# A change to a kernel

A Trainium2 kernel in raw Bass. Each change is traced through the code before it is run; then its result is given, and at the end why.

## The inputs

From the reference program:

~~~python
kernel_name = 'mk_vit_tower_cls_d2_tok_img1024_r4_d69e80'
~~~

The reference program's inputs, by name, type and shape:

~~~text
x: float32 [8, 512, 256, 4]
cls_tok: float32 [1, 1, 256]
L0_tok_weight: float32 [256, 4]
L0_tok_weighted_sum: float32 [256, 256]
L0_attn_sf_w: float32 [256, 256]
L0_attn_sf_b: float32 [256]
L0_attn_mask: float32 [256, 256]
L0_attn_wq: float32 [256, 256]
L0_attn_bq: float32 [256]
L0_attn_wk: float32 [256, 256]
L0_attn_bk: float32 [256]
L0_attn_wv: float32 [256, 256]
L0_attn_bv: float32 [256]
L0_attn_wo: float32 [256, 256]
L0_attn_bo: float32 [256]
L0_attn_ff1_w: float32 [1024, 256]
L0_attn_ff1_b: float32 [1024]
L0_attn_ff2_w: float32 [256, 1024]
L0_attn_ff2_b: float32 [256]
L0_attn_g1: float32 [256]
L0_attn_b1: float32 [256]
L0_attn_g2: float32 [256]
L0_attn_b2: float32 [256]
L0_attn_g3: float32 [256]
L0_attn_b3: float32 [256]
L0_ffn_w_gate: float32 [704, 256]
L0_ffn_w_up: float32 [704, 256]
L0_ffn_w_down: float32 [256, 704]
L1_attn_w_in: float32 [1024, 256]
L1_attn_b_in: float32 [1024]
L1_attn_w_conv: float32 [512, 1, 4]
L1_attn_b_conv: float32 [512]
L1_attn_w_xproj: float32 [32, 512]
L1_attn_w_dt: float32 [16, 512]
L1_attn_b_dt: float32 [16]
L1_attn_w_out: float32 [256, 512]
L1_ffn_W_qkv: float32 [256, 768]
L1_ffn_b_qkv: float32 [768]
L1_ffn_W_gate: float32 [256, 8]
L1_ffn_b_gate: float32 [8]
L1_ffn_W_experts: float32 [8, 256, 256]
L1_ffn_b_experts: float32 [8, 256]
~~~

## The kernel

This version passes the check below. Parts that the changes do not touch are left out, as marked.

~~~python
import concourse.bass as bass
from concourse import mybir
from contextlib import ExitStack
import numpy as np
FP32 = mybir.dt.float32
BF16 = mybir.dt.bfloat16
U32 = mybir.dt.uint32
ALU = mybir.AluOpType
ACT = mybir.ActivationFunctionType
AX = mybir.AxisListType.X
P = 128
B, S, D, DP1 = 8, 512, 256, 4
KD = D // P
NH, HD = 16, 16
# ... lines 15 to 18 left out
E = 8
TB = S // P
# ... lines 21 to 43 left out
def past(eng, sem, value):
    if not isinstance(value, int) or value > 0:
        eng.wait_ge(sem, value)
class Chain:
    def __init__(self, eng, sem, base=0):
        self.eng, self.sem, self.base, self.n = eng, sem, base, 0
# ... lines 50 to 61 left out
    def sb(self, name, shape, dt=FP32):
        return self.ctx.enter_context(self.nc.sbuf_tensor(f"{self.name}_{name}", shape, dt))
    def sem(self, name):
        self.used.append(self.nc.alloc_semaphore(f"{self.name}_{name}"))
        return self.used[-1]
# ... lines 67 to 74 left out
def col(env, name, k=0):
# ... lines 76 to 79 left out
        self.region, self.sem, self.at, self.loads = region, sem, 0, []
# ... lines 81 to 110 left out
def pass_constants(nc, env, io):
    a = Area(nc, "const")
    with a.ctx:
# ... lines 114 to 117 left out
        def _(sp):
# ... lines 119 to 121 left out
            sp.dma_start(env.h[0:B, 0, :], io["cls_tok"][0].to_broadcast([B, D])).then_inc(s_in, 16)
# ... lines 123 to 136 left out
def pass_tokens(nc, env, io):
    a = Area(nc, "tok")
    KT = DP1 * KD
    ps = env.ps
    with a.ctx:
# ... lines 142 to 163 left out
        def _(sp):
            load_weight(sp, wsT[:, :, :], io["wsT"], s_w)
            sp.dma_start(wd[:, :, :], io["wdT"].rearrange("d o -> (d o)").rearrange("(a n) -> a n", a=1)
                         .to_broadcast([P, DP1 * D]).rearrange("p (d o) -> p d o", d=DP1)).then_inc(s_w, 16)
# ... lines 168 to 171 left out
            for s, u, n in looped_tiles(sp):
                if known(s) == 0:
                    continue
                for half, used in enumerate((s_tok0, s_tok)):
                    if known(s) >= 3:
                        sp.wait_ge(used, s - 2)
                    ks = slice(half * KT // 2, (half + 1) * KT // 2)
                    sp.dma_start(xin[:, u, ks, :], io["xk"][s - 1, :, ks, :]).then_inc(s_xin[2 * half + u], 16)
# ... lines 180 to 255 left out
        def _(dve):
# ... lines 257 to 271 left out
            for s, u, n in looped_tiles(dve, 5):
# ... lines 273 to 282 left out
                nc.vector.tensor_scalar(x0[:, u, :], env.h[:, s, :], mv[:, u, 0:1], rs[:, u, 0:1],
                                        ALU.subtract, ALU.mult).then_inc(s_x0, 1)
# ... lines 285 to 290 left out
class Norm:
    def __init__(self, nc, env, a):
        self.nc, self.env = nc, env
# ... lines 294 to 301 left out
        nc, env = self.nc, self.env
# ... lines 303 to 309 left out
        nc, env = self.nc, self.env
# ... lines 311 to 314 left out
    def apply(self, dve, src, s, u, s_T):
# ... lines 316 to 318 left out
        self.nc.vector.tensor_scalar(self.z[:, u, :], src, self.mv[:, u, 0:1], self.rs[:, u:u + 1],
                                     ALU.subtract, ALU.mult).then_inc(self.s_z, 1)
QK_W = 4 * P
SLOTS = 6
RUNS = ((0, 3), (3, 2), (5, 1))
HG = 4
NG = NH // HG
HALF = NH // 2
# ... lines 327 to 330 left out
def load_stacks(sp, io, m, b, qs, ks, sem, runs=RUNS):
    for at, n in runs:
        rows = slice(0, 2 * HD * n, 2) if at == 0 else slice(2 * HD * (at - 3) + 1, 2 * HD * (at - 3 + n), 2)
# ... lines 334 to 337 left out
def pass_qkv(nc, env, io):
    a = Area(nc, "qkv")
    ps = env.ps
    with a.ctx:
# ... lines 342 to 355 left out
        s_took = a.sem("took")
# ... lines 357 to 471 left out
        def _(act):
# ... lines 473 to 498 left out
            def take_class(b):
# ... lines 500 to 503 left out
                nc.scalar.activation(cls_p[:, b % 2, 0, :], ps[0:NH, 6 + b % 2, :], ACT.Relu).then_inc(s_cls, 1)
# ... lines 505 to 513 left out
        def _(pool):
# ... lines 515 to 518 left out
            def class_value():
# ... lines 520 to 522 left out
                pool.sem_inc(s_took, 1)
                ch.link(nc.gpsimd.tensor_copy(v0p[:, 0, :], row))
                pool.sem_inc(s_took, 1)
                ch.link(nc.gpsimd.tensor_tensor(v0r[:, :], row, v0p[:, 0, :], ALU.subtract))
                pool.sem_inc(s_took, 1)
                ch.link(nc.gpsimd.tensor_copy(v0p[:, 1, :], v0r[:, :]))
                pool.sem_inc(s_took, 1)
                nc.gpsimd.tensor_tensor(v0p[:, 2, :], v0r[:, :], v0p[:, 1, :], ALU.subtract).then_inc(s_v0p, 1)
                pool.wait_ge(s_v0p, 1)
                pool.sem_inc(s_took, 1)
# ... lines 533 to 542 left out
        def _(dve):
# ... lines 544 to 559 left out
            def split(s, u):
                dve.wait_ge(s_p0, s + 1)
                past(dve, s_p2, s - 1)
                nc.vector.tensor_tensor(by_block(rest[:, u, :]), by_block(qkf[:, u, :]), part_of(parts, u, 0), ALU.subtract).then_inc(s_rest, 1)
# ... lines 564 to 573 left out
            def class_part(b, i):
# ... lines 575 to 580 left out
                if i == 0:
                    nc.vector.tensor_tensor(rest_c, whole, part[:, 0, :], ALU.subtract).then_inc(c_cls, 1)
                elif i == 1:
                    nc.vector.tensor_copy(part[:, 1, :], rest_c).then_inc(c_cls, 1)
                else:
                    nc.vector.tensor_tensor(part[:, 2, :], rest_c, part[:, 1, :], ALU.subtract).then_inc(s_clsp, 1)
# ... lines 587 to 613 left out
        self.qs, self.ks = (area.sb(f"{m}{n}", [HD * SLOTS, HALF, S], BF16) for m in ("qs", "ks"))
# ... lines 615 to 619 left out
        at, f = self.n * HALF * (HD + 1), HALF * (HD + 1)
        sp.dma_start(self.v[:, :, :], io["v_all"][bass.ds(1 + TB * b, TB), :, at:at + f].rearrange("n p f -> p n f"))\
            .then_inc(self.s_values, 16)
class Causal:
    def __init__(self, nc):
        self.area = Area(nc, "first")
        self.s_stacks, self.s_values, self.s_cls = (self.area.sems(n, 2) for n in ("stacks", "values", "cls"))
        self.s_const = self.area.sem("const")
    def reserve(self):
        self.first = Half(self.area, 0, self.s_stacks[0], self.s_values[0])
# ... lines 630 to 635 left out
        for at, n in runs:
# ... lines 637 to 643 left out
        for at, n in RUNS:
# ... lines 645 to 648 left out
def pass_causal(nc, env, io):
    a = Area(nc, "causal")
    ps = env.ps
    R = HD * SLOTS
    with a.ctx:
# ... lines 654 to 665 left out
        s_sc, s_relu, s_p = (a.sems(n, HG) for n in ("sc", "relu", "p"))
        s_pv, s_ctxs, s_t, s_o, c_dve = (a.sem(n) for n in ("pv", "ctxs", "t", "o", "c_dve"))
        block = a.block()
        STEPS = NG * TB
        def bank_of(q, j):
            return BANKS[(HG * q + j) % len(BANKS)]
        def weighed(j, kt):
            at = kt * S - kt * (kt - 1) // 2 * P
            return w[:, j, at:at + S - kt * P]
        @block.sync
        def _(sp):
# ... lines 677 to 680 left out
            for b in range(1, B):
                if b >= 2:
                    sp.wait_ge(s_pv, STEPS * (b - 2) + TB * (NG - 1) + 1)
                ahead.load_class(sp, io, b)
                for half in range(2):
                    sp.wait_ge(s_sc[HG - 1], STEPS * (b - 1) + STEPS // 2 * (half + 1))
                    halves[half].load_stacks(sp, io, b)
                    sp.wait_ge(s_pv, STEPS * (b - 1) + STEPS // 2 * (half + 1))
                    halves[half].load_values(sp, io, b)
        @block.tensor
        def _(pe):
# ... lines 692 to 697 left out
            def scores(b, g, kt):
# ... lines 699 to 702 left out
                for j in range(HG):
                    last_q, last_j = divmod(HG * q + j - len(BANKS), HG)
                    past(pe, s_p[last_j] if last_j % 2 else s_relu[last_j], last_q + 1)
                    nc.tensor.matmul(ps[:, bank_of(q, j), kt * P:S], halves[half].ks[:, hh + j, kt * P:(kt + 1) * P],
                                     halves[half].qs[:, hh + j, kt * P:S], start=True, stop=True).then_inc(s_sc[j], 1)
# ... lines 708 to 716 left out
            def values(b, g, kt):
                q = STEPS * b + TB * g + kt
                half, hh = g // 2, HG * (g % 2)
                bank = 4 + g % 2
                for j in range(HG):
                    pe.wait_ge(s_p[j], q + 1)
                    last = nc.tensor.matmul(ps[2 * HD * j:2 * HD * j + HD + 1, bank, kt * P:S],
                                            halves[half].v[:, kt, (hh + j) * (HD + 1):(hh + j + 1) * (HD + 1)],
                                            weighed(j, kt), start=False, stop=(kt == TB - 1),
                                            skip_group_check=True, tile_position=(0, 2 * HD * j))
                last.then_inc(s_pv, 1)
# ... lines 728 to 753 left out
        def _(act):
            def weigh(b, g, kt):
                q = STEPS * b + TB * g + kt
                for j in (0, 2):
                    act.wait_ge(s_sc[j], q + 1)
                    past(act, s_pv, q - TB + 1)
                    nc.scalar.activation(weighed(j, kt), ps[:, bank_of(q, j), kt * P:S], ACT.Relu).then_inc(s_relu[j], 1)
            def take(b, g):
                n = NG * b + g
                act.wait_ge(s_pv, TB * (n + 1))
# ... lines 764 to 774 left out
        def _(pool):
            pool.wait_ge(s_const, CONSTS)
            for b in range(0, B):
                for g in range(NG):
                    for kt in range(TB):
                        for j in (0, 2):
                            pool.wait_ge(s_relu[j], STEPS * b + TB * g + kt + 1)
                            nc.gpsimd.tensor_tensor(weighed(j, kt)[:, 0:P], weighed(j, kt)[:, 0:P], causal[:, 0:P],
                                                    ALU.mult).then_inc(s_p[j], 1)
        @block.vector
        def _(dve):
# ... lines 786 to 788 left out
            dve.sem_inc(s_prod, 1)
# ... lines 790 to 795 left out
            def weigh(b, g, kt):
                q = STEPS * b + TB * g + kt
                for j in (1, 3):
                    dve.wait_ge(s_sc[j], q + 1)
                    past(dve, s_pv, q - TB + 1)
                    nc.vector.scalar_tensor_tensor(weighed(j, kt), ps[:, bank_of(q, j), kt * P:S], 0.0,
                                                   causal[:, 0:S - kt * P], ALU.max, ALU.mult).then_inc(s_p[j], 1)
            def divide(b, g):
# ... lines 804 to 811 left out
                nc.vector.tensor_tensor(o.rearrange("p t (j d) -> p t j d", d=HD), sums[:, :, :, 0:HD],
                                        den[:, 1, :, :].rearrange("p t (j a) -> p t j a", a=1)
                                        .to_broadcast([P, TB, HG, HD]), ALU.mult).then_inc(s_o, 1)
# ... lines 815 to 839 left out
def round_blocks(nc, rows, done):
    for q in rows:
        q.ch.did(nc.vector.tensor_reduce(q.top, q.x_blocks, AX, ALU.max, apply_absolute_value=True))
# ... lines 843 to 863 left out
    for q, sem in zip(rows, done):
        q.ch.wait()
        nc.vector.tensor_tensor(q.val, q.val, q.spacing, ALU.subtract).then_inc(sem, 1)
# ... lines 867 to 879 left out
        q.ch.did(nc.vector.tensor_reduce(q.top, q.x_blocks, AX, ALU.max, apply_absolute_value=True))
# ... lines 881 to 889 left out
    for q, sem in zip(rows, masked):
        q.ch.wait()
        nc.vector.tensor_scalar(q.spacing.bitcast(U32), q.val.bitcast(U32), 0x7F800000, None, ALU.bitwise_and).then_inc(sem, 1)
def snap_blocks(dve, nc, rows, gaps, done):
    for q, (sem, value) in zip(rows, gaps):
        dve.wait_ge(sem, value)
        q.ch.did(nc.vector.scalar_tensor_tensor(q.val, q.gap, MAGIC, q.val, ALU.add, ALU.add))
    for q, sem in zip(rows, done):
        q.ch.wait()
        nc.vector.scalar_tensor_tensor(q.val, q.val, MAGIC, q.gap, ALU.subtract, ALU.subtract).then_inc(sem, 1)
# ... lines 900 to 902 left out
    ps = env.ps
# ... lines 904 to 1063 left out
def pass_fp4(nc, env, io):
    a = Area(nc, "fp4")
    ps = env.ps
    GW = I4 // 2
    T_Z, G0, U0, T_H, DN = 0, 1, 3, 5, 7
    with a.ctx:
# ... lines 1070 to 1098 left out
        def _(sp):
# ... lines 1100 to 1105 left out
            for i in range(3):
                sp.dma_start(runs[:, i * n:(i + 1) * n, :], zero.to_broadcast([P, n, BLANK * D])).then_inc(env.s_blank_z, 16)
# ... lines 1108 to 1246 left out
        def _(dve):
# ... lines 1248 to 1270 left out
            for s, u, n in tiles():
# ... lines 1272 to 1277 left out
                qs, masked, gaps, done = zip(*rows)
# ... lines 1279 to 1295 left out
def pass_ssm_in(nc, env, io):
    a = Area(nc, "ssm")
    ps = env.ps
    X0, Z16, T0, PR = 0, 4, 5, 7
    H = DC - 1
    with a.ctx:
# ... lines 1302 to 1355 left out
        def _(pe):
            pre.wait(pe)
            def turn(b):
                w = width(b)
                for t in range(1 if w == B else TB):
                    s = 0 if w == B else 1 + TB * b + t
                    bank = T0 if w == B else T0 + (1 + t) % 2
# ... lines 1363 to 1403 left out
        def _(act):
            pre.wait(act)
            def take_zT(b):
                n = b + 1
                w = width(b)
                for t in range(1 if w == B else TB):
                    s = 0 if w == B else 1 + TB * b + t
                    bank = T0 if w == B else T0 + (1 + t) % 2
# ... lines 1412 to 1462 left out
        def _(dve):
# ... lines 1464 to 1500 left out
            dve.sem_inc(s_xb0, 1)
# ... lines 1502 to 1515 left out
def pass_experts(nc, env, io):
    a = Area(nc, "moe")
    ps = env.ps
# ... lines 1519 to 1525 left out
    with a.ctx:
# ... lines 1527 to 1537 left out
        w_b = flat_x[:, 6 * S * 2:6 * S * 2 + B * D].rearrange("p (b d) -> p b d", b=B)
# ... lines 1539 to 1564 left out
        after = room.rearrange("p a t -> p (a t)")[0:1, 0:2 * NSLOT * E].rearrange("p (n j e) -> p n j e", n=2, e=E)
# ... lines 1566 to 1585 left out
        s_u, s_e, s_l, s_m, s_a, s_ys, s_y0, s_h0, s_mm, s_h, c_dve = (
            a.sem(n) for n in ("u", "e", "l", "m", "a", "ysc", "y0s", "h0", "mm", "h", "c_dve"))
# ... lines 1588 to 1590 left out
        s_T, s_zT, s_g, s_mx, s_ex, s_qk, s_v, s_p0, s_rest, s_p1, s_p2, s_va = (
            a.sem(n) for n in ("T", "zTs", "gs", "mx", "exs", "qk", "vs", "p0", "rests", "p1", "p2", "va"))
# ... lines 1593 to 1611 left out
        def _(sp):
# ... lines 1613 to 1640 left out
            for j in range(NSLOT):
# ... lines 1642 to 1649 left out
                sp.dma_start(zs[j % NY], io["sorted"][bass.ds(row, P), :]).then_inc(s_zs[j % NY], 16)
            for j in range(NSLOT - LAST, NSLOT):
                row = sp.value_load(slot_row[0:1, j:j + 1], min_val=0, max_val=ROWS - P)
                sp.wait_ge(s_y, j + 1)
                sp.dma_start(io["sorted"][bass.ds(row, P), :], y[j % NY]).then_inc(s_last, 16)
# ... lines 1655 to 1660 left out
        def _(pe):
# ... lines 1662 to 1671 left out
            def carry(p):
# ... lines 1673 to 1679 left out
                last.then_inc(s_mm, 1)
# ... lines 1681 to 1806 left out
        def _(act):
# ... lines 1808 to 1812 left out
            nc.scalar.activation(t[:, EX, :], t[:, ABS, :], ACT.Exp, scale=-1.0).then_inc(s_e, 1)
# ... lines 1814 to 1816 left out
            nc.scalar.activation(t[:, AA, :], t[:, M, :], ACT.Exp, scale=-1.0).then_inc(s_a, 1)
# ... lines 1818 to 1861 left out
            act.wait_ge(s_mx, 1)
            nc.scalar.activation(ex[:, :, :], ex[:, :, :], ACT.Exp).then_inc(s_ex, 1)
            act.wait_ge(s_slots, 1)
            for j in range(NSLOT):
                e = act.value_load(slot_e[0:1, j:j + 1], min_val=0, max_val=E - 1)
                past(act, s_dM, j - NW + 1)
                nc.scalar.copy(w_now[:, j % NW, :, :].rearrange("p k d -> p (k d)"),
                               we[:, bass.ds(e, 1), :].rearrange("p a f -> p (a f)")).then_inc(s_dW, 1)
        @block.gpsimd
        def _(pool):
            nc.gpsimd.memset(no[:, :], 0.0)
            def deviation(p):
# ... lines 1874 to 1880 left out
                nc.gpsimd.tensor_tensor(nm[:, u, 0:w], no[:, :].to_broadcast([P, w]), nm[:, u, 0:w], ALU.subtract).then_inc(s_rs, 1)
# ... lines 1882 to 1904 left out
            for j in range(NSLOT - LAST):
                row = pool.value_load(slot_row[0:1, j:j + 1], min_val=0, max_val=ROWS - P)
                pool.wait_ge(s_y, j + 1)
                nc.gpsimd.dma_start(io["sorted"][bass.ds(row, P), :], y[j % NY]).then_inc(s_yout[j % NY], 16)
# ... lines 1909 to 1911 left out
        def _(dve):
# ... lines 1913 to 1949 left out
            def carried(p):
                dve.wait_ge(s_mm, p + 1)
# ... lines 1952 to 1998 left out
            def keep_class():
                dve.wait_ge(s_q0, 1)
                nc.vector.tensor_tensor(env.qk0[:, :, :], ps[:, QK[0], :].rearrange("p (n t) -> p n t", t=P)[:, :, 0:B],
                                        bias_4[:, :].rearrange("p (n a) -> p n a", a=1).to_broadcast([P, 4, B]), ALU.add)\
                    .then_inc(s_kq0, 1)
                dve.wait_ge(s_kq0, 1)
                for k in range(KD):
                    for w in range(2):
                        last = nc.vector.tensor_tensor(
                            kq[:, k, w, :, :], env.head_mask[:, k, :].rearrange("p (a h) -> p a h", a=1).to_broadcast([P, B, NH]),
                            env.qk0[:, 2 - 2 * w + k, :].rearrange("p (b a) -> p b a", a=1).to_broadcast([P, B, NH]), ALU.mult)
# ... lines 2010 to 2015 left out
            def slots():
# ... lines 2017 to 2019 left out
                ch.link(nc.vector.tensor_tensor(n, ps[0:1, CN, 0:E], base[0:1, :], ALU.subtract))
                ch.link(nc.vector.tensor_tensor(full[:, :, :], n.rearrange("p (e a) -> p e a", a=1).to_broadcast([1, E, NT]),
                                                steps[0:1, :].rearrange("p (a i) -> p a i", a=1).to_broadcast([1, E, NT]),
                                                ALU.is_gt))
                ch.link(nc.vector.tensor_reduce(t, full[:, :, :], AX, ALU.add))
                ch.link(nc.vector.tensor_tensor(order[:, :, :], t.rearrange("p (a e) -> p a e", a=1).to_broadcast([1, E, E]),
                                                upto[0:1, :].rearrange("p (i e) -> p i e", i=E), ALU.mult))
                ch.link(nc.vector.tensor_reduce(last, order[:, :, :], AX, ALU.add))
                ch.link(nc.vector.tensor_tensor(after[:, 0, :, :],
                                                number[0:1, :].rearrange("p (j a) -> p j a", a=1).to_broadcast([1, NSLOT, E]),
                                                last.rearrange("p (a e) -> p a e", a=1).to_broadcast([1, NSLOT, E]), ALU.is_ge))
                ch.did(nc.vector.tensor_reduce(slot_f[:, 0, :], after[:, 0, :, :], AX, ALU.add))
                ch.link(nc.vector.tensor_tensor(after[:, 1, :, :], after[:, 0, :, :],
                                                t.rearrange("p (a e) -> p a e", a=1).to_broadcast([1, NSLOT, E]), ALU.mult))
                ch.link(nc.vector.tensor_reduce(slot_f[:, 1, :], after[:, 1, :, :], AX, ALU.add))
                ch.did(nc.vector.tensor_scalar(slot_e[:, :], slot_f[:, 0, :], float(E - 1), None, ALU.min))
                ch.link(nc.vector.scalar_tensor_tensor(slot_f[:, 2, :], slot_f[:, 0, :], float(CAP // P), slot_f[:, 1, :],
                                                       ALU.mult, ALU.subtract))
# ... lines 2038 to 2040 left out
            def weigh():
                nc.vector.tensor_tensor(ex[:, :, :], top[:, :, :], top[:, :, 0:1].to_broadcast([P, NT, E]), ALU.subtract).then_inc(s_mx, 1)
                ch = Chain(dve, s_n, 1)
                dve.wait_ge(s_ex, 1)
                ch.link(nc.vector.tensor_reduce(total[:, :], ex[:, :, :], AX, ALU.add))
                ch.link(nc.vector.reciprocal(share[:, :], total[:, :]))
                nc.vector.tensor_tensor(gates[:, :, :], ex[:, :, 0:2],
                                        share[:, :].rearrange("p (s a) -> p s a", a=1).to_broadcast([P, NT, 2]), ALU.mult)
# ... lines 2049 to 2052 left out
            def result(j):
# ... lines 2054 to 2058 left out
                nc.vector.tensor_tensor(y[j % NY], ps[:, D_Y[j % 2], 0:D],
                                        b_rep[:, bass.ds(e, 1), :].rearrange("p a d -> p (a d)"), ALU.add).then_inc(s_y, 1)
# ... lines 2061 to 2089 left out
UNITS = 2 * B
MAXIMA = 4 * HALF
VW = HALF * (HD + 1)
LOADED = STACKS + 16
class Heads:
    def __init__(self, env, keep):
        rows = HD * SLOTS + 3
        self.qs = env.o.bitcast(BF16)[0:rows, 0:NT - 1, :].rearrange("p (a h) t -> p a h t", a=4)
        self.ks = env.x.bitcast(BF16)[0:rows, 0:NT - 1, :].rearrange("p (a h) t -> p a h t", a=4)
        early, at = env.early[1], 0
        self.v = early[:, at:at + 4 * TB * VW].rearrange("p (a t f) -> p a t f", a=4, t=TB)
        at += 4 * TB * VW
        self.room = early[:, at:at + 3 * S].rearrange("p (a t) -> p a t", t=S)
        at += 3 * S
        self.v0 = early[0:B, at:at + 2 * VW]
        at += 2 * VW
        self.own = early[0:HALF, at:at + VW].rearrange("h (g d) -> h g d", d=HD + 1)
        self.end = at + VW
        self.s_load, self.s_w = keep.sems("load", 4), keep.sem("heads_w")
    def load(self, sp, io, b, half, buf):
        load_stacks(sp, io, half, b, self.qs[:, buf, :, :], self.ks[:, buf, :, :], self.s_load[buf])
        sp.dma_start(self.v[:, buf, :, :], io["v_all"][bass.ds(1 + TB * b, TB), :, half * VW:(half + 1) * VW]
                     .rearrange("n p f -> p n f")).then_inc(self.s_load[buf], 16)
    def load_piece(self, sp, io, b, half, buf, i):
        if i < len(RUNS):
            load_stacks(sp, io, half, b, self.qs[:, buf, :, :], self.ks[:, buf, :, :], self.s_load[buf], RUNS[i:i + 1])
        else:
            sp.dma_start(self.v[:, buf, :, :], io["v_all"][1 + TB * b:1 + TB * (b + 1), :, half * VW:(half + 1) * VW]
                         .rearrange("n p f -> p n f")).then_inc(self.s_load[buf], 16)
# ... lines 2119 to 2121 left out
class Slot:
    def __init__(self, s, i=None):
        self.s, self.i = s, i
    def has(self, k):
        return self.i is not None or 0 <= self.s - k < UNITS
    def follows(self):
        return self.i is not None or self.s >= 3
    def n(self, k):
        return self.s - k if self.i is None else 4 * self.i + (self.s - k)
    def b(self, k):
        return (self.s - k) // 2 if self.i is None else 2 * self.i + (self.s - k) // 2
    def half(self, k):
        return (self.s - k) % 2
    def buf(self, k):
        return (self.s - k) % 4
# ... lines 2137 to 2141 left out
def pass_attend(nc, env, io):
    a = Area(nc, "attend")
    ps = env.ps
    R = HD * SLOTS
    CR, KR, NR = 72, 96, 104
    SPLIT = slice(KR, NR + HALF)
    GROUPS = ((0, 3), (32, 2), (64, 1))
    RING = 3
    SC, MX, CTX, MISC = 0, RING, 2 * RING, 2 * RING + 1
    with a.ctx:
# ... lines 2152 to 2158 stand in the diff
        v0r = a.sb("v0r", [B, 2 * VW])
        prod = a.sb("prod", [P, KD, B])
        own_s = a.sb("own_s", [HALF, 2, B])
        mx = a.sb("mx", [P, TB, HALF])
        mm = a.sb("mm", [P, TB, HALF])
        side = a.sb("side", [P, TB, P])
# ... lines 2165 to 2175 left out
        cls = a.sb("cls", [B, D])
        ctx, turned = room[:, 0:2, :], room[:, 2, :]
        den = a.sb("den", [P, TB, HG])
        o = a.sb("o", [P, 2, TB, HG * HD])
# ... lines 2180 to 2185 stand in the diff
        s_sc, s_p = (a.sems(n, HG) for n in ("sc", "p"))
        land = env.early[0][:, 0:8 * D].rearrange("p (n d) -> p n d", n=8)
        s_land, s_e, s_e1 = a.sems("land", 8), a.sem("e"), a.sem("e1")
        s_pv, s_ctxs, s_t, s_n, s_o, c_max, c_cls, c_div, s_cw, s_took, s_zero, s_cls, s_out, c_parts = (
            a.sem(n) for n in ("pv", "ctxs", "t", "n", "os", "c_max", "c_cls", "c_div", "cws", "took", "zero",
# ... lines 2191 to 2196 stand in the diff
                sp.wait_ge(s_o, NG * b + NG)
                sp.sem_inc(s_took, 1)
                sp.dma_start(io["out"][bass.ds(b, 1), 1:S + 1, :].rearrange("a (t p) d -> p (a t) d", p=P),
                             env.h[:, bass.ds(1 + TB * b, TB), :]).then_inc(s_out, 16)
            def class_rows():
# ... lines 2202 to 2213 left out
                for at, n in GROUPS:
# ... lines 2215 to 2225 left out
            for x in slots():
                if x.has(1):
                    u = x.half(1)
                    sp.wait_ge(s_np, x.n(1) + 1)
                    past(sp, s_pv, STEPS * (x.n(1) - 1))
                    sp.sem_inc(s_took, 1)
                    for c in range(3):
                        sp.dma_start(qs[R + c:R + c + 1, x.buf(1), :, :], nparts[NR:NR + HALF, c, :]).then_inc(s_nmd[u], 16)
                if x.has(2) and (x.i is not None or x.s + 2 < UNITS):
                    sp.wait_ge(s_pv, STEPS * (x.n(2) + 1))
                    sp.sem_inc(s_took, 1)
                    heads.load(sp, io, x.b(-2), x.half(2), x.buf(2))
                if x.has(1):
                    sp.wait_ge(s_oc, x.n(1) + 1)
                    sp.sem_inc(s_took, 1)
                    sp.dma_start(io["o_cls"][bass.ds(x.b(1), 1), u * HALF * HD:(u + 1) * HALF * HD],
# ... lines 2242 to 2251 left out
        def _(pe):
# ... lines 2253 to 2256 left out
                                            env.head_mask[:, m, half * HALF:(half + 1) * HALF], prod[:, m, :],
                                            start=(m == 0), stop=(m == KD - 1))
            last.then_inc(s_self, 1)
            def max_scores(x, h, t):
# ... lines 2261 to 2268 stand in the diff
                    if x.i is None and x.s == 2:
                        pe.wait_ge(s_one, 1)
                    pe.wait_ge(s_nmd[x.half(2)], 48 * (x.b(2) + 1))
                g, kt = k // TB, k % TB
# ... lines 2273 to 2280 stand in the diff
                g, kt = k // TB, k % TB
                if kt == 0:
                    if n == 0 and g == 0:
                        pe.wait_ge(s_vb, 112)
                    if g == 0:
                        pe.wait_ge(s_cwp, n + 1)
                    past(pe, s_ctxs, 2 * n + g)
                    nc.tensor.matmul(ps[:, CTX, :], vb[:, b, half, 2 * HD * HG * g:2 * HD * HG * (g + 1)],
                                     cwp[:, half, :], start=True, stop=False, skip_group_check=True)
            def values(n, half, buf, k):
                g, kt = k // TB, k % TB
                for j in range(HG):
# ... lines 2293 to 2299 stand in the diff
                pe.wait_ge(s_ctxs, group + 1)
                past(pe, before, count)
                for t in range(TB):
                    last = nc.tensor.transpose(ps[:, MISC, t * P:(t + 1) * P], ctx[:, parity, t * P:(t + 1) * P],
                                               env.ident[:, :])
                last.then_inc(s_t, 1)
            def side_work(x, k):
                c = x.n(1)
                if k == 1 and x.has(1):
                    pe.wait_ge(s_nm, c + 1)
                    past(pe, s_oc, c)
                    past(pe, s_n, 2 * x.n(2) - 1)
                    for t in range(TB):
                        last = nc.tensor.transpose(ps[:, MISC, t * P:(t + 1) * P], side[:, t, :], env.ident[:, :])
                    last.then_inc(s_A, 1)
                if k == 2 and x.follows():
                    turn(2 * x.n(2) - 1, 1, *((s_AT, c + 1) if x.has(1) else (s_oc, UNITS)))
                if k == 4 and x.has(1):
                    pe.wait_ge(s_P, c + 1)
                    past(pe, s_n, 2 * x.n(2))
                    pe.sem_inc(s_took, 1)
# ... lines 2321 to 2324 left out
                if k == 5 and x.has(1):
                    pe.wait_ge(s_PT, c + 1)
                    pe.sem_inc(s_took, 1)
                    for t in range(TB):
                        last = nc.tensor.matmul(ps[0:HALF, MISC, 0:VW], pT[:, t, :], v[:, x.buf(1), t, :],
                                                start=(t == 0), stop=(t == TB - 1))
                    last.then_inc(s_C, 1)
                if k == 6 and x.has(2):
                    turn(2 * x.n(2), 0, *((s_t2, c + 1) if x.has(1) else (s_n, 2 * x.n(2))))
                if k == 7 and x.has(1):
                    pe.wait_ge(s_t2, c + 1)
                    past(pe, s_n, 2 * x.n(2) + 1)
                    pe.sem_inc(s_took, 1)
                    nc.tensor.matmul(ps[0:1, MISC, 0:VW], env.ones[0:HALF, 0:1], t1[:, 1, :, :].rearrange("h g d -> h (g d)"),
                                     start=True, stop=True).then_inc(s_D, 1)
# ... lines 2340 to 2359 stand in the diff
        def _(act):
            def take(group, parity):
                act.wait_ge(s_pv, TB * (group + 1))
                past(act, s_t, group - 1)
                nc.scalar.copy(ctx[:, parity, :], ps[:, CTX, :]).then_inc(s_ctxs, 1)
            def class_work(x, k):
                c, u = x.n(1), x.half(1)
                if k == 1 and x.has(1):
# ... lines 2368 to 2370 left out
                if k == 2 and x.has(1):
                    act.wait_ge(s_AT, c + 1)
                    past(act, s_cwp, c)
                    nc.scalar.activation(cw[:, :], turned[0:CR, :], ACT.Exp)
                    nc.scalar.activation(cwp[:, u, :], turned[0:CR, :], ACT.Exp).then_inc(s_cw, 1)
                if k == 3 and x.has(1):
# ... lines 2377 to 2379 left out
                    nc.scalar.activation(m1[:, 3:4], own_s[:, u, bass.ds(x.b(1), 1)], ACT.Exp, bias=m1[:, 2:3])\
                        .then_inc(s_ps, 1)
                    nc.scalar.activation(pc[:, :], turned[KR:KR + HALF, :], ACT.Exp, bias=m1[:, 2:3]).then_inc(s_P, 1)
            for x in slots():
                c, u = x.n(1), x.half(1)
                for k in range(STEPS):
# ... lines 2386 to 2392 stand in the diff
                            if j == 3 and k == 4:
                                take(2 * x.n(2), 0)
# ... lines 2395 to 2401 stand in the diff
                    if k == 4 and x.has(1):
                        act.wait_ge(s_B, c + 1)
                        past(act, s_C, c)
                        nc.scalar.copy(pT[:, :, :], ps[:, MISC, 0:TB * HALF].rearrange("p (t h) -> p t h", h=HALF))\
# ... lines 2406 to 2408 left out
        def _(pool):
            def add(group, parity, b, g):
                pool.wait_ge(s_n, group + 1)
                pool.wait_ge(s_e, TB * (b + 1))
                pool.sem_inc(s_took, 1)
                rows = bass.ds(1 + TB * b, TB)
                hs = env.h[:, rows, HG * HD * g:HG * HD * (g + 1)]
                nc.gpsimd.tensor_tensor(hs, hs, o[:, parity, :, :], ALU.add).then_inc(s_o, 1)
            def parts(x):
# ... lines 2418 to 2423 left out
                pool.sem_inc(s_took, 1)
# ... lines 2425 to 2427 left out
                ch.link(nc.gpsimd.tensor_tensor(rest, minus, p[0], ALU.subtract))
                pool.sem_inc(s_took, 1)
                ch.link(nc.gpsimd.tensor_copy(p[1], rest))
                nc.gpsimd.tensor_tensor(p[2], rest, p[1], ALU.subtract).then_inc(s_np, 1)
                pool.wait_ge(s_np, c + 1)
                pool.sem_inc(s_took, 1)
            def class_weights(x):
# ... lines 2435 to 2437 left out
                pool.sem_inc(s_took, 1)
                ch.link(nc.gpsimd.tensor_tensor(cw[:, :], cw[:, :], cwp[:, u, :], ALU.subtract))
                pool.sem_inc(s_took, 1)
                ch.link(nc.gpsimd.tensor_copy(cwp[32:64, u, :], cw[32:64, :]))
                pool.sem_inc(s_took, 1)
                ch.link(nc.gpsimd.tensor_copy(cw1[64:CR, :], cw[64:CR, :]))
                pool.sem_inc(s_took, 1)
# ... lines 2445 to 2450 stand in the diff
                past(pool, s_e, i - 3)
                for j in range(2):
                    at = 2 * (i % 4) + j
                    nc.gpsimd.indirect_dma_start(land[:, at, :], None, io["sorted"],
                                                 bass.IndirectOffsetOnAxis(ap=env.pos[:, s, j:j + 1], axis=0))\
                        .then_inc(s_land[at], 16)
            def combine(i):
# ... lines 2458 to 2461 left out
                pool.sem_inc(s_took, 1)
                ch.link(nc.gpsimd.tensor_tensor(land[:, at:at + 2, :], land[:, at:at + 2, :],
                                                env.gates[:, s, :].rearrange("p (j a) -> p j a", a=1).to_broadcast([P, 2, D]),
                                                ALU.mult))
                pool.sem_inc(s_took, 1)
                ch.link(nc.gpsimd.tensor_tensor(env.h[:, s, :], env.h[:, s, :], land[:, at, :], ALU.add))
                pool.sem_inc(s_took, 1)
# ... lines 2469 to 2471 left out
            pool.sem_inc(s_took, 1)
            ch.link(nc.gpsimd.tensor_copy(v0p[:, 0, :], v0))
            pool.sem_inc(s_took, 1)
            ch.link(nc.gpsimd.tensor_tensor(v0r[:, :], v0, v0p[:, 0, :], ALU.subtract))
            pool.sem_inc(s_took, 1)
            ch.link(nc.gpsimd.tensor_copy(v0p[:, 1, :], v0r[:, :]))
            pool.sem_inc(s_took, 1)
            nc.gpsimd.tensor_tensor(v0p[:, 2, :], v0r[:, :], v0p[:, 1, :], ALU.subtract).then_inc(s_v0p, 1)
            pool.wait_ge(s_v0p, 1)
            pool.sem_inc(s_took, 1)
            nc.gpsimd.memset(vb[:, :, :, :], 0.0).then_inc(s_zero, 1)
# ... lines 2483 to 2488 stand in the diff
                for i in owed:
                    fetch(i)
                if x.follows():
                    add(2 * x.n(2) - 1, 1, x.b(3), 2 * x.half(3) + 1)
                for i in owed:
                    if x.follows():
                        pool.wait_ge(s_o, 2 * x.n(2))
                    elif x.s == 0:
                        pool.wait_ge(s_one, 1)
                    past(pool, s_e, i)
                    pool.sem_inc(s_took, 1)
                    combine(i)
                pool.wait_ge(s_e, min(2 * x.s + 2, NT))
                pool.sem_inc(s_took, 1)
                if x.has(2):
                    add(2 * x.n(2), 0, x.b(2), 2 * x.half(2))
            end = Slot(UNITS - 1)
            add(2 * UNITS - 1, 1, end.b(0), 2 * end.half(0) + 1)
        @block.vector
        def _(dve):
            nc.vector.memset(side[:, :, :], 0.0)
# ... lines 2510 to 2512 left out
            def largest(x):
                unit = x.n(0)
                dve.wait_ge(s_mx, MAXIMA * (unit + 1))
                past(dve, s_A, unit)
                rows = bass.ds(TB * x.b(0), TB)
                at = E + x.half(0) * HALF
                env.take_wait_dve()
# ... lines 2520 to 2532 stand in the diff
                ch = Chain(dve, c_cls, CL * c)
                dve.wait_ge(s_AT, c + 1)
                past(dve, s_P, c)
                ch.link(nc.vector.reduce_max(m1[:, 0:1], turned[KR:KR + HALF, :], AX))
                ch.link(nc.vector.tensor_tensor(m1[:, 1:2], m1[:, 0:1], own_s[:, x.half(1), bass.ds(x.b(1), 1)], ALU.max))
# ... lines 2538 to 2550 left out
            def class_divide(x):
# ... lines 2552 to 2557 left out
                nc.vector.tensor_tensor(oc[:, :, :], row[:, :, 0:HD],
                                        rc[:, :].rearrange("p (h a) -> p h a", a=1).to_broadcast([1, HALF, HD]),
                                        ALU.mult).then_inc(s_oc, 1)
            def divide(group, parity):
                dve.wait_ge(s_t, group + 1)
                past(dve, s_o, group - 1)
                sums = ps[:, MISC, :].rearrange("p (t j d) -> p t j d", j=HG, d=2 * HD)
                nc.vector.reciprocal(den[:, :, :], sums[:, :, :, HD:HD + 1].rearrange("p t j d -> p t (j d)")).then_inc(c_div, 1)
                dve.wait_ge(c_div, group + 1)
                nc.vector.tensor_tensor(o[:, parity, :, :].rearrange("p t (j d) -> p t j d", d=HD), sums[:, :, :, 0:HD],
                                        den[:, :, :].rearrange("p t (j a) -> p t j a", a=1)
                                        .to_broadcast([P, TB, HG, HD]), ALU.mult).then_inc(s_n, 1)
            for x in slots():
                for k in range(STEPS):
                    for t in range(TB):
                        if t == 1 and k == 2 and x.has(1):
                            class_max(x)
                        if t == 1 and k == 3 and x.follows():
                            divide(2 * x.n(2) - 1, 1)
                        if t == 3 and k == 5 and x.has(1):
                            class_own(x)
                        if t == 3 and k == 6 and x.has(2):
# ... lines 2580 to 2586 stand in the diff
                if x.has(0):
                    largest(x)
            divide(2 * UNITS - 1, 1)
            dve.wait_ge(s_clsin, 16)
            dve.wait_ge(s_e, NT)
            env.take_wait_dve()
# ... lines 2593 to 2595 left out
def build(nc, io):
    keep = Area(nc, "keep")
    with keep.ctx:
        env = Lasting()
        env.h = keep.sb("h", [P, NT, D])
        env.x = keep.sb("x", [P, NT, D])
        env.o = keep.sb("o", [P, NT, D])
        env.ident = keep.sb("ident", [P, P])
        env.cols = keep.sb("cols", [P, NCOLS])
        env.ones = keep.sb("ones", [P, P])
        env.mhalf = keep.sb("mhalf", [P, 1])
        env.eps = keep.sb("eps", [P, 1])
        env.qk0 = keep.sb("qk0", [P, 4, B])
        env.kbd = keep.sb("kbd", [P, KD, NH])
        env.head_mask = keep.sb("head_mask", [P, KD, NH])
        env.gap = keep.sb("gap", [P, 1])
        env.ps = keep.ctx.enter_context(nc.psum_tensor("ps", [P, 8, 512], FP32))
        env.gap_pool = keep.sb("gap_pool", [P, 1])
# ... lines 2614 to 2617 left out
        env.take_wait_dve, env.take_wait_pool = take_wait_dve, take_wait_pool
        env.early = [keep.sb("early0", [P, 6400]), keep.sb("early1", [P, 5400])]
        env.ahead = {}
        for name, region in (("qkv", 0), ("mlp", 1), ("fp4", 0), ("ssm", 1), ("scan", 1), ("moe", 0)):
            env.ahead[name] = Ahead(env.early[region], keep.sem(f"w_{name}"))
# ... lines 2623 to 2638 left out
        at = w.at
        for e in range(E):
            w.matrix(io["W_experts"][e])
        w.we = env.early[0][:, at:w.at].rearrange("p (e f) -> p e f", e=E)
        w.b_g, w.b_v, w.route = w.row(io["b_gate"]), w.row(io["b_v1"]), w.row(io["route"])
        w.tri = w.rows(io["tri"])
        at = w.at
        env.pos = env.early[0][:, at:at + 2 * NT].bitcast(U32).rearrange("p (s j) -> p s j", j=2)
        env.gates = env.early[0][:, at + 2 * NT:at + 4 * NT].rearrange("p (s j) -> p s j", j=2)
        env.heads = Heads(env, keep)
        env.cs = env.early[1][:, env.heads.end:env.heads.end + (NT - 1) * GC].rearrange("p (n c) -> p n c", c=GC)
        env.s_blank, env.s_blank_z = keep.sem("blank"), keep.sem("blank_z")
        env.planes = env.x.rearrange("p n d -> p (n d)")[:, BLANK * D:BLANK * D + 5 * SEQ].rearrange("p (n t) -> p n t", n=5)
        for step in PASSES:
# ... lines 2653 to 2658 left out
            elif step is not pass_causal:
                step(nc, env, io)
PASSES = [pass_constants, pass_tokens, pass_qkv, pass_causal, pass_mlp, pass_fp4, pass_ssm_in, pass_experts, pass_attend]
def kernel(**inputs):
# ... lines 2663 to 2674 left out
    sent = {
# ... lines 2676 to 2679 left out
        "head_mask": by_element(_np.kron(_np.eye(NH, dtype=_np.float32), _np.ones((1, HD), _np.float32))).T,
        "row_pick": _np.kron(_np.eye(P, B, dtype=_np.float32), _np.ones((1, NH), _np.float32)),
        "own": _np.kron(_np.eye(NH, dtype=_np.float32), _np.ones((1, HD + 1), _np.float32)),
# ... lines 2683 to 2732 left out
def scratch(nc, io):
    io["qk_parts"] = nc.dram_tensor("qk_parts", (2, SLOTS, P, NT, P), BF16, kind="Internal").ap()
    io["v_all"] = nc.dram_tensor("v_all", (NT, P, NH * (HD + 1)), FP32, kind="Internal").ap()
# ... lines 2736 to 2741 left out
~~~

## The check

Each version is built for the chip and then run in the instruction-level simulator with its race detector on. The run must end, and the outputs must be finite and agree with the reference within bounds. A version can fail by a data race, a semaphore race, a deadlock, NaN or inf, wrong values, a read of memory that it has not written, or a refusal by the build. The simulator fills memory that was never written with NaN and refuses most reads of bytes that still belong to an earlier tile. The race detector takes semaphore waits and drains, with what follows from them, as order. Queue order serves between TensorE's matmuls and transposes, except in the row-tile case below; on another engine it does not order a compute instruction's write after an earlier compute instruction's read, whatever the distance. It also counts as data races, when nothing orders them, two engines on one PSUM bank and 32-partition quadrant, reads included; two matmuls from different row tiles of one tiling mode into one bank and quadrant; and two Pool instructions in which different Q7 cores both read or both write the same 16 partitions, the cores being counted from each operand's start partition. A wait on an engine's compute instruction covers its earlier compute instructions. Most reads of SBUF or PSUM bytes last written under another tensor's name are refused, padding included.

## Change 1, to the kernel above

~~~diff
--- before.py
+++ after.py
@@ -2152,7 +2152,8 @@
         heads = env.heads
         qs, ks, v, room, v0, own = heads.qs, heads.ks, heads.v, heads.room, heads.v0, heads.own
         s_load, s_w = heads.s_load, heads.s_w
-        w = a.sb("w", [P, HG, 2, S])
+        w_a = a.sb("w", [P, HG, 2, S])
+        w_b = env.early[0][:, 8 * D:8 * D + HG * 2 * S].rearrange("p (j u t) -> p j u t", j=HG, u=2)
         vbd = a.sb("vbd", [HALF, B, 2, HALF, HD + 1])
         vb = a.sb("vb", [CR, B, 2, HALF * 2 * HD], BF16)
         v0p = a.sb("v0p", [B, 3, 2 * VW], BF16)
@@ -2180,6 +2181,7 @@
         s_one, s_prod, s_self, s_vb, s_diag, s_clsin, s_v0p, c_v0, s_cwp, c_cw = (
             a.sem(n) for n in ("one", "prods", "self", "vbs", "diag", "clsin", "v0ps", "c_v0", "cwps", "c_cw"))
         s_nmd = a.sems("nmd", 2)
+        s_mm = a.sem("mm")
         s_msc, s_mx, s_nm, s_A, s_AT, s_np, s_D1, s_P, s_ps, s_B, s_PT, s_C, s_t2, s_D, s_oc, s_oo = (
             a.sem(n) for n in ("msc", "mxs", "nm", "A", "AT", "np", "D1", "P", "pss", "B", "PT", "C", "t2", "D",
                                "ocs", "oo"))
@@ -2191,6 +2193,8 @@
                                "cls", "out", "c_parts"))
         block = a.block()
         STEPS = 2 * TB
+        def weighed(j, k):
+            return (w_a, w_b)[k // 2 % 2][:, j, k % 2, :]
         @block.sync
         def _(sp):
             def store(b):
@@ -2261,8 +2265,15 @@
                 i = TB * h + t
                 if i == 0:
                     pe.wait_ge(s_load[x.buf(0)], LOADED * (x.turn(0) + 1))
-                past(pe, s_mx, MAXIMA * x.n(0) + (i - RING + 1 if i >= RING else (-1, 0, 0)[i]))
-                nc.tensor.matmul(ps[:, MX + i % RING, :], qs[0:R, x.buf(0), h, t * P:(t + 1) * P], ks[0:R, x.buf(0), h, :],
+                if x.s < 2:
+                    at = MAXIMA * x.s + i
+                    past(pe, s_mx, (at - 2 * RING) // 2 * 2 + 2)
+                    bank = at % (2 * RING)
+                else:
+                    first = (58, 60, 60) if x.s == 2 else [MAXIMA * x.n(0) + n for n in (-2, -1, 0)]
+                    past(pe, s_mx, MAXIMA * x.n(0) + i - RING + 1 if i >= RING else first[i])
+                    bank = MX + i % RING
+                nc.tensor.matmul(ps[:, bank, :], qs[0:R, x.buf(0), h, t * P:(t + 1) * P], ks[0:R, x.buf(0), h, :],
                                  start=True, stop=True).then_inc(s_msc, 1)
             def scores(x, k, j):
                 if k == 0 and j == 0:
@@ -2273,8 +2284,10 @@
                 i = HG * k + j
                 if i >= RING:
                     pe.wait_ge(s_p[(i - RING) % HG], STEPS * x.n(2) + (i - RING) // HG + 1)
+                elif x.s == 2:
+                    pe.wait_ge(s_mx, (62, 62, 64)[i])
                 else:
-                    past(pe, s_p[(2, 3, 1)[i]], STEPS * x.n(2))
+                    pe.wait_ge(s_p[(2, 3, 1)[i]], STEPS * x.n(2))
                 nc.tensor.matmul(ps[:, SC + i % RING, :], ks[:, x.buf(2), HG * g + j, kt * P:(kt + 1) * P],
                                  qs[:, x.buf(2), HG * g + j, :], start=True, stop=True).then_inc(s_sc[j], 1)
             def class_values(n, b, half, k):
@@ -2293,7 +2306,7 @@
                     pe.wait_ge(s_p[j], STEPS * n + k + 1)
                     last = nc.tensor.matmul(ps[2 * HD * j:2 * HD * j + HD + 1, CTX, :],
                                             v[:, buf, kt, (HG * g + j) * (HD + 1):(HG * g + j + 1) * (HD + 1)],
-                                            w[:, j, kt % 2, :], start=False, stop=(kt == TB - 1),
+                                            weighed(j, k), start=False, stop=(kt == TB - 1),
                                             skip_group_check=True, tile_position=(0, 2 * HD * j))
                 last.then_inc(s_pv, 1)
             def turn(group, parity, before, count):
@@ -2340,20 +2353,23 @@
             for x in slots():
                 for k in range(STEPS):
                     for j in range(HG):
-                        if j == 1 and k and x.has(2):
-                            class_values(x.n(2), x.b(2), x.half(2), k - 1)
                         if j == (2 if k % TB == 1 else 1):
                             side_work(x, k)
-                        if j == 3:
+                        if j == 1 and k % TB == 2 and x.has(2):
+                            class_values(x.n(2), x.b(2), x.half(2), k - 2)
+                        if j == 3 and k % 2 == 0:
                             if k and x.has(2):
+                                values(x.n(2), x.half(2), x.buf(2), k - 2)
                                 values(x.n(2), x.half(2), x.buf(2), k - 1)
                             if k == 0 and x.follows():
+                                values(x.n(3), x.half(3), x.buf(3), STEPS - 2)
                                 values(x.n(3), x.half(3), x.buf(3), STEPS - 1)
                         if x.has(0):
                             max_scores(x, k, j)
                         if x.has(2):
                             scores(x, k, j)
             end = Slot(UNITS - 1)
+            values(end.n(0), end.half(0), end.buf(0), STEPS - 2)
             values(end.n(0), end.half(0), end.buf(0), STEPS - 1)
             turn(2 * UNITS - 1, 1, s_n, 2 * UNITS - 1)
         @block.scalar
@@ -2386,7 +2402,7 @@
                     kt = k % TB
                     if x.has(2):
                         q = STEPS * x.n(2) + k
-                        past(act, s_pv, q - 1)
+                        past(act, s_pv, q - 3)
                         for j in range(HG):
                             if j == 3 and k == 0 and x.follows():
                                 take(2 * x.n(2) - 1, 1)
@@ -2395,7 +2411,7 @@
                             if j == 3:
                                 class_work(x, k)
                             act.wait_ge(s_sc[j], q + 1)
-                            nc.scalar.activation(w[:, j, kt % 2, :], ps[:, SC + (HG * k + j) % RING, :], ACT.Exp)\
+                            nc.scalar.activation(weighed(j, k), ps[:, SC + (HG * k + j) % RING, :], ACT.Exp)\
                                 .then_inc(s_p[j], 1)
                     if not x.has(2):
                         class_work(x, k)
@@ -2445,6 +2461,17 @@
                 nc.gpsimd.tensor_tensor(cwp[64:CR, u, :], cw[64:CR, :], cw1[64:CR, :], ALU.subtract).then_inc(s_cwp, 1)
                 pool.wait_ge(s_cwp, c + 1)
                 pool.sem_inc(s_took, 1)
+            def class_sides(x):
+                pool.wait_ge(s_mm, x.n(1) + 1)
+                pool.sem_inc(s_took, 1)
+                rows = bass.ds(TB * x.b(1), TB)
+                at = E + x.half(1) * HALF
+                for r, n in GROUPS:
+                    last = nc.gpsimd.tensor_tensor(
+                        side[:, :, r:r + HALF * n].rearrange("p t (a h) -> p t a h", a=n),
+                        env.cs[:, rows, at:at + HALF].rearrange("p t (a h) -> p t a h", a=1).to_broadcast([P, TB, n, HALF]),
+                        mm[:, :, :].rearrange("p t (a h) -> p t a h", a=1).to_broadcast([P, TB, n, HALF]), ALU.subtract)
+                last.then_inc(s_nm, 1)
             ORDER = list(range(1, NT)) + [0]
             def fetch(i):
                 s = ORDER[i]
@@ -2483,6 +2510,7 @@
             nc.gpsimd.memset(ks[R:R + 3, :, :, :], 1.0).then_inc(s_one, 1)
             for x in slots():
                 if x.has(1):
+                    class_sides(x)
                     parts(x)
                     class_weights(x)
                 owed = [i for i in (2 * x.s, 2 * x.s + 1) if i < NT]
@@ -2520,13 +2548,8 @@
                 nc.vector.tensor_tensor(mm[:, :, :], mx[:, :, :], env.cs[:, rows, at:at + HALF], ALU.max).then_inc(c_max, 1)
                 dve.wait_ge(c_max, unit + 1)
                 env.take_wait_dve()
-                for r, n in GROUPS:
-                    nc.vector.tensor_tensor(
-                        side[:, :, r:r + HALF * n].rearrange("p t (a h) -> p t a h", a=n),
-                        env.cs[:, rows, at:at + HALF].rearrange("p t (a h) -> p t a h", a=1).to_broadcast([P, TB, n, HALF]),
-                        mm[:, :, :].rearrange("p t (a h) -> p t a h", a=1).to_broadcast([P, TB, n, HALF]), ALU.subtract)
                 nc.vector.tensor_scalar(side[:, :, NR:NR + HALF], mm[:, :, :], -1.0, None, ALU.mult)
-                nc.vector.tensor_copy(side[:, :, KR:KR + HALF], env.cs[:, rows, NH + at:NH + at + HALF]).then_inc(s_nm, 1)
+                nc.vector.tensor_copy(side[:, :, KR:KR + HALF], env.cs[:, rows, NH + at:NH + at + HALF]).then_inc(s_mm, 1)
             CL = 2 + 1 + 1
             def class_max(x):
                 c = x.n(1)
@@ -2580,7 +2603,13 @@
                             divide(2 * x.n(2), 0)
                         if t == 3 and k == 7 and x.has(1):
                             class_divide(x)
-                        if x.has(0):
+                        at = TB * k + t
+                        if x.s < 2:
+                            if t % 2:
+                                dve.wait_ge(s_msc, MAXIMA * x.n(0) + at + 1)
+                                bank = (MAXIMA * x.s + at - 1) % (2 * RING)
+                                nc.vector.tensor_reduce(mx[:, t - 1:t + 1, k], ps[:, bank:bank + 2, :], AX, ALU.max).then_inc(s_mx, 2)
+                        elif x.has(0):
                             dve.wait_ge(s_msc, MAXIMA * x.n(0) + TB * k + t + 1)
                             nc.vector.tensor_reduce(mx[:, t, k:k + 1], ps[:, MX + (TB * k + t) % RING, :], AX, ALU.max)\
                                 .then_inc(s_mx, 1)
~~~

### Trace

1. Hunks in the diff's order.
- `w` becomes `w_a`, plus `w_b`, a view of `env.early[0]` at columns 8D to 8D+HG*2*S.
- New semaphore `s_mm`.
- `weighed(j, k)` selects one of four step buffers.
- `max_scores`: for `x.s < 2` the bank is `at % 6` with new waits. Slot 2 gets special first waits `(58, 60, 60)`.
- `scores`: slot 2 waits on `s_mx` at `(62, 62, 64)`.
- `values` reads `weighed`. The PE loop issues two `values` per even k, and `class_values` moves to k = 2 and 6. The tail gains `values(STEPS - 2)`.
- ACT waits `s_pv` at q-3 and writes `weighed`.
- Pool gains `class_sides`, which writes `side` and increments `s_nm`. DVE's `largest` loses those three ops and increments `s_mm`.
- DVE in slots 0 and 1 reduces two banks per instruction and increments `s_mx` by 2.

2. Do the bytes of `w_b` collide with others? D = 256, so it spans columns 2048 to 6144 of 6400. `land` spans 0 to 2048, so they are disjoint. `env.pos` and `env.gates` start at `w.at` after the experts and rows. The preceding sizes are in left-out lines, so their start cannot be formed exactly. Four times NT = 33 is 132 columns, so they can sit above 6144. This stays open, with nothing printed against it. ACT writes each `w_b` buffer before PE reads it, under the same tensor name. The operand is SBUF fp32, like `w_a`.

3. Does the four-step ring of weights hold? Step q overwrites the buffer of q-4, which `values` of q-4 must have read: `s_pv` ≥ q-3, exactly `past(act, s_pv, q - 3)`. Can PE supply it? For unit n at k=0 (q = 8n) the need is 8n-3. PE issued values(4),(5) at k=6 of the previous slot, so `s_pv` = 8n-2. At k=1 the need is 8n-2, met. At k=3 the need is 8n, given by values(6),(7) at k=0, j=3. At k=4 it is 8n+1, given at k=2, j=3. At k=7 it is 8n+4, given at k=4, j=3. No cycle.

4. CTX bank order. `class_values` with k-2 = 0 and 4 still runs at `kt == 0`. At k=2 it waits `s_ctxs` ≥ 2n. ACT supplies that in `take(2n-1, 1)` at k=0, j=3, which waits `s_pv` ≥ 8n, and PE issues values(7) just before `scores(x, 0, 3)`. At k=6 it waits 2n+1, from `take(2n, 0)` at k=4, j=3. That needs `s_pv` ≥ 8n+4, and values(3) is issued at k=4, j=3 before the score. `values` of each group follows its `class_values` at j=3. The tail issues 6 and 7 for unit 15, so `s_pv` ends at 128. This closes.

5. `class_sides`: who orders `mm` and `side`? Pool waits `s_mm` ≥ c+1, incremented by the last op of `largest`; that wait covers DVE's earlier ones. PE's transposes wait `s_nm`, which now comes after both DVE and Pool. DVE's next `largest` has `past(dve, s_A, unit)`, which follows PE and therefore Pool's reads of `mm`. Column groups 0:24, 32:48 and 64:72 are apart from DVE's 96:104 and 104:112. All Pool operands are SBUF, starting at partition 0. Ordered.

6. Are slots static? `slots()` takes no engine, and Pool uses `2 * x.s` as a Python number in `owed` for every slot, so `x.s == 2` names the real slot 2.

7. Slots 0 and 1, with MAXIMA = 32 and six banks. Matmul at goes to bank at%6. DVE's pair (at-1, at) reads `ps[:, bank:bank + 2, :]` with bank 0, 2 or 4. At at=6 PE waits (0)//2*2+2 = 2, so pair (0,1) has been read. At at=5 the value is 0, with no wait. At at=37 it is 32. At at=63: (57)//2*2+2 = 58, and the earlier holder of bank 3 was 57, in pair (56,57). Correct. The output `mx[:, t - 1:t + 1, k]` is [P, 2] for two reduced rows, so shapes agree. A reduce across two PSUM banks is one input. The Trainium skill says in "Advanced Engine Details and Errata" that trn2 can read several banks in one instruction.

8. Progress in slot 1. DVE's `class_max` (k=2, t=1) needs `s_AT`, from PE's k=1, j=2 transposes, ahead of local matmul 6, whose predecessors need `s_mx` ≤ 32. `class_own` (k=5, t=3) follows DVE's pair (20,21), which PE issued before its k=5, j=2 side work. PE's local 28 needs `s_mx` ≥ 56, given by pair (22,23) right after `class_own`. No deadlock.

9. The handover into slot 2. Where do the last six matmuls of slot 1 lie? 58→4, 59→5, 60→0, 61→1, 62→2, 63→3. Their reduces raise `s_mx` as follows: pair (58,59) to 60, (60,61) to 62, (62,63) to 64.
`scores` uses banks 0, 1, 2 with waits 62, 62, 64: all match.
`max_scores` in slot 2 uses `MX + i % RING` = 3, 4, 5 with `first = (58, 60, 60)`. Banks 4 and 5 last held 58 and 59, so 60 is right. Bank 3 last held 63, not 57, so it needs 64, but the code waits only 58.

10. Does some other wait cover i=0? At slot 2, k=0, j=0, none of the side, class or values branches fires, since they are at j = 1 or 3. `max_scores` runs before `scores`, so the 62 and the `s_nmd` waits come later. The other wait is `s_load[x.buf(0)]`, for a first load into buffer 2; printed reloads hang on `s_pv`, not on `s_mx`, and its initial issue is in left-out lines. PE's last slot 1 waits are 58 for at=62 and 63, and `s_t2` and `s_n` at k=7, earlier in DVE's stream. So after matmul 63, PE may immediately write bank 3 with slot 2's first matmul, `start=True`.

11. Meanwhile DVE at slot 1, k=7, t=3 first runs `class_divide`, then waits `s_msc` ≥ 64, and reads banks 2 and 3. Nothing orders that read before PE's write. Both touch bank 3 on all quadrants. "PSUM — Partial Sum Buffer" in the Trainium skill states that a TensorE write with a VectorE read on one bank and quadrant collides, with no arbitration. If PE wins, the maximum of head 7, tile 3 of unit 1 also comes from unit 2's scores, but the missing order is met first.

12. Weighing. The rings of weights, the CTX order and the Pool split all close. `w_b` against `env.pos` stays unproved but plausible. The bank 3 handover is a missing order on every schedule: wait 58 where 64 is needed. Wrong values could follow from it, but the race detector should report it first. Forecast: a data race in PSUM bank 3 between slot 2's first max matmul and DVE's reduce of pair (62,63).

Verdict before the run: it fails with a data race (chance of passing: 4 in 100).

### Result

The version failed with a data race.

~~~text
PsumBankConflict: PSUM bank conflict (core 0): DVE READ(ps) and the earlier PE WRITE(ps) both use PSUM bank 3, partitions 0-31, and nothing orders them: the earlier instruction is PE instruction #5031 and engine DVE is only synchronized with PE instructions through #5030.
Prior Instruction I-25251 :  PE Matmult wait:S[attend_mxs]>=58 out=[dt.float32@ps_set+1536:[[4096, 128], [1, 512]]] in=[dt.bfloat16@keep_x_set+8192:[[16896, 96], [1, 512]], dt.bfloat16@keep_o_set+8192:[[16896, 96], [1, 128]]] start_tensor_calc=True stop_tensor_calc=True tile_size=(128, 128) tile_position=(0, 0)  update:S[attend_msc]++1
Current Instruction I-31783 : DVE TensorReduce out=[dt.float32@attend_mx_set+23:[[32, 128], [8, 2]]] in=[dt.float32@ps_set+1024:[[4096, 128], [512, 2], [1, 512]]] op=AluOpType.max axis=AxisListType.X  update:S[attend_mxs]+=2
~~~

## Trying a fix

Step 9 found this fault: PE #5031 waits `s_mx` at 58, the first entry of `first`, while DVE's pair read covers banks 2 and 3 and ends at 64. The same line slips again for later slots: bank 3 last held i=30 and bank 4 i=31, so `(-2, -1, 0)` must be `(-1, 0, 0)`.

~~~diff
--- before.py
+++ after.py
@@ -2271,5 +2271,5 @@
                     bank = at % (2 * RING)
                 else:
-                    first = (58, 60, 60) if x.s == 2 else [MAXIMA * x.n(0) + n for n in (-2, -1, 0)]
+                    first = (64, 60, 60) if x.s == 2 else [MAXIMA * x.n(0) + n for n in (-1, 0, 0)]
                     past(pe, s_mx, MAXIMA * x.n(0) + i - RING + 1 if i >= RING else first[i])
                     bank = MX + i % RING
~~~

Waiting for 64 puts the reduce of pair (62, 63) before slot 2's first write to bank 3, and the later slots regain their old waits. No cycle arises: `class_divide` and that pair need only PE work already issued in slot 1. What remains is a fault hidden so far, chiefly `w_b` against `env.pos` and `env.gates`, whose start rests on left-out lines, or an order in the Pool split. Chance of passing: 82 in 100.

The patched version passed the check.

The run confirms the corrected waits together; the steady entries were not tested alone, and the patched version was not run on a chip. The patch cures the fault. In slot 2 the first `max_scores` matmul now follows the read of pair (62,63), as it must. The `scores` matmuls whose own waits are only 62 are queued behind it and so follow that read too. The try's "must be `(-1, 0, 0)`" says more than is needed for i=2: bank 5 last held i=29 and needs only -2. The 0 there adds no order, since i=1 before it on PE already waits for 0.

## Why change 1 failed

Two engines on one PSUM bank and quadrant need an order; the rule stands in the check and in the Trainium skill's "PSUM — Partial Sum Buffer". Before the change `max_scores` kept to three banks in every slot, and the waits `(-1, 0, 0)` covered each bank's last read at every unit boundary. That page says the hardware does not arbitrate, so a chip could collide or hand DVE unit 2's scores.

The trace in hindsight. The forecast was right. Steps 9 to 11 decided it, and they hold. Step 10 has one slip, which changes nothing: in slot 1 `past(pe, s_n, 2 * x.n(2) + 1)` has the value -1, so `past` emits no `s_n` wait at k = 7, and of the two only `s_t2` is waited for.

One fault was missed. Step 1 records only that slot 2 gets special first waits, and no later step tests the list for slots 3 onward. In slot 3 bank 3 needs `s_mx` 95 and gets 94; bank 4 needs 96 and gets 95. The patched version mends this, though no run met that fault by itself.

Step 2 left `w_b` against `env.pos` open because of left-out lines. The patched version leaves `w_b` alone and passes, which settles that doubt for the simulator, along with the weight ring and the Pool split. Step 10 noted that the first load of buffer 2 is not printed; the failing run shows that it did not order the pair's read before the write.

To carry over. Where a PSUM ring changes its bank map between phases, list for each first write the last tile that held that bank and the count its read produces. Do this at the handover and again at each steady unit boundary, because 32 tiles over three banks shift the residues.
